# Recommendation model: embedding lookups, pairwise dot products, three-layer top network

A Trainium2 kernel in raw Bass, and a series of changes to it. Each change is traced through the code, then its result is given.

Thirteen small embedding tables are looked up by matmuls of split tables against one-hot matrices that the vector engine builds from broadcast ids; the other thirteen are gathered row by row from the gpsimd queue into six `gathered` slots and transposed on the tensor engine. Every result passes through a bank of `fill_ps` into `vec`, copied by the scalar or the vector engine. Gram matmuls on groups of four samples give the pairwise products, which are rearranged, turned and fed with the dense vector through two matmul layers and a final weighted sum into `y`. The scalar, vector and tensor engines walk the same list `STEPS`, and counting semaphores order the producers and consumers of every buffer. Semaphores such as `fill_copied_act`, `fill_made`, `piece_used` and `hot_made` also hold back the reuse of banks, pieces and slots.

## The inputs

The reference program's inputs, by name, type and shape:

~~~text
r_dense_proj: float32 [512, 128]
ids: int32 [512, 26]
tbl_0: float32 [1250, 128]
tbl_1: float32 [12500, 128]
tbl_2: float32 [1000, 128]
tbl_3: float32 [1000, 128]
tbl_4: float32 [1250, 128]
tbl_5: float32 [1250, 128]
tbl_6: float32 [1000, 128]
tbl_7: float32 [1000, 128]
tbl_8: float32 [1000, 128]
tbl_9: float32 [12500, 128]
tbl_10: float32 [125000, 128]
tbl_11: float32 [12500, 128]
tbl_12: float32 [1250, 128]
tbl_13: float32 [12500, 128]
tbl_14: float32 [12500, 128]
tbl_15: float32 [12500, 128]
tbl_16: float32 [1250, 128]
tbl_17: float32 [12500, 128]
tbl_18: float32 [12500, 128]
tbl_19: float32 [1000, 128]
tbl_20: float32 [1250, 128]
tbl_21: float32 [1000, 128]
tbl_22: float32 [1250, 128]
tbl_23: float32 [1000, 128]
tbl_24: float32 [1250, 128]
tbl_25: float32 [1000, 128]
W_top1: float32 [607, 512]
b_top1: float32 [512]
W_top2: float32 [512, 256]
b_top2: float32 [256]
W_top3: float32 [256, 1]
~~~

## The kernel

This version passes the check below.

~~~python
from contextlib import ExitStack
import concourse.bass as bass
from concourse import mybir
F32 = mybir.dt.float32
F32R = mybir.dt.float32r
I32 = mybir.dt.int32
ALU = mybir.AluOpType
ACT = mybir.ActivationFunctionType
P = 128
TILES = 4
D = 128
FEATURES = 26
VECS = FEATURES + 1
NPAIRS = VECS * (VECS - 1) // 2
S = 4
QUAD = P // S
GROUPS = P // S
UNIT = 8
UNITS = GROUPS // UNIT
GBANKS = 2
HID1, HID2 = 512, 256
HP = 125
ROUNDS = [[2], [3, 6], [7, 8], [19, 21], [23, 25], [0, 4], [5, 12]]
NK = [8, 8, 8, 8, 8, 10, 10]
NR = len(ROUNDS)
WIDE = 2
ONEHOT = [f for fs in ROUNDS for f in fs]
FIRST_OF = [sum(len(fs) for fs in ROUNDS[:r]) for r in range(NR)]
NH = len(ONEHOT)
MAXK = max(NK)
GATHERED = [f for f in range(FEATURES) if f not in ONEHOT]
BATCHES = [GATHERED[0:4], GATHERED[4:7], GATHERED[7:10], GATHERED[10:13]]
NB = len(BATCHES)
MAXB = max(len(b) for b in BATCHES)
PIECE = 2
PIECES = [(r, i) for r in range(NR) for i in range(NK[r] // PIECE)]
TSLOTS = 3
PSLOTS = 3
HOTS = PIECE * PSLOTS
GSLOTS = 6
FBANKS = 4
SLOT_OF = [0] + [f + 1 for f in GATHERED] + [f + 1 for f in ONEHOT]
FIRST_GATHERED = 1
FIRST_HOT = 1 + len(GATHERED)
HALF = VECS // 2
PAIR_COLS = HALF + 1
THIRDS = 3
THIRD = VECS // THIRDS
KROWS = THIRD * PAIR_COLS
def order_of_work():
    def gram(t, *units):
        return [("gram", t, u) for u in units]
    def batch(t, i):
        return [("batch", t, i)]
    def hot(r):
        return [("hot", r)]
    out = hot(0) + [("dense",)] + hot(1) + batch(0, 0) + batch(0, 1) + hot(2) + batch(0, 2) + batch(0, 3)
    out += hot(3) + batch(1, 0) + batch(1, 1) + hot(4) + batch(1, 2) + hot(5) + batch(1, 3) + batch(2, 0)
    out += hot(6) + batch(2, 1) + batch(2, 2) + gram(0, 0, 1, 2, 3)
    out += gram(1, 0) + batch(2, 3) + [("turn", 0)] + gram(1, 1) + [("l1", 0)] + gram(1, 2) + [("h1t", 0)]
    out += gram(1, 3) + [("l2", 0)] + gram(2, 0) + [("turn", 1)] + batch(3, 0) + gram(2, 1)
    out += [("l1", 1)] + gram(2, 2) + [("h1t", 1)] + batch(3, 1) + gram(2, 3) + [("l2", 1)] + batch(3, 2)
    out += [("turn", 2)] + batch(3, 3) + gram(3, 0) + [("l1", 2)] + gram(3, 1) + [("h1t", 2)] + gram(3, 2)
    out += [("l2", 2)] + gram(3, 3) + [("turn", 3), ("l1", 3), ("h1t", 3), ("l2", 3)]
    return out
STEPS = order_of_work()
FILLS = []
for step in STEPS:
    if step[0] == "hot":
        FILLS += [("fill", FIRST_OF[step[1]] + k) for k in range(len(ROUNDS[step[1]]))]
    elif step[0] in ("dense", "batch"):
        FILLS.append(step)
FILL_OF = {s: i for i, s in enumerate(FILLS)}
assert sorted(FILLS) == sorted([("dense",)] + [("fill", o) for o in range(NH)]
                               + [("batch", t, i) for t in range(TILES) for i in range(NB)])
LAST_FILL = [max(i for i, s in enumerate(FILLS) if s[0] != "batch" or s[1] == t) for t in range(TILES)]
BY_DVE = [s[0] == "batch" and i > FILL_OF["fill", NH - 1] for i, s in enumerate(FILLS)]
L2_BANK = FBANKS - 1
BANK_OF = [i % FBANKS if i <= FILL_OF["fill", NH - 1] else (i - FILL_OF["fill", NH - 1]) % (FBANKS - 1)
           for i in range(len(FILLS))]
FORMER = [max([j for j in range(i) if BANK_OF[j] == BANK_OF[i]], default=None) for i in range(len(FILLS))]
LAST_IN_L2 = max(i for i in range(len(FILLS)) if BANK_OF[i] == L2_BANK)
LANDS = [16 * sum(len(BATCHES[m % NB]) for m in range(n % GSLOTS, n + 1, GSLOTS)) for n in range(TILES * NB)]
def piece(r, i):
    return PIECES.index((r, i))
BC_LANDS = [16 * sum(len(ROUNDS[m]) for m in range(r % TSLOTS, r + 1, TSLOTS)) for r in range(NR)]
TABLE_LANDS = [2 * n for n in BC_LANDS]
def build(nc, ins, out):
    tables = [ins[f"tbl_{f}"] for f in range(FEATURES)]
    W1, W2 = ins["W_top1"], ins["W_top2"]
    assert all(tables[f].shape[0] == HP * NK[r] for r in range(NR) for f in ROUNDS[r])
    with ExitStack() as ctx:
        def sb(name, shape, dt):
            return ctx.enter_context(nc.sbuf_tensor(name, shape, dt))
        def sem(name):
            return ctx.enter_context(nc.semaphore(name))
        vec = sb("vec", [P, TILES, P, QUAD], F32)
        gathered = sb("gathered", [P, GSLOTS, MAXB, D], F32)
        dense = sb("dense", [P, TILES, D], F32)
        dense_t = sb("dense_t", [P, TILES, P], F32)
        ids_sb = sb("ids_sb", [P, TILES, FEATURES], I32)
        ident = sb("ident", [P, P], F32)
        row_id8_i = sb("row_id8_i", [P, 8], I32)
        row_id8 = sb("row_id8", [P, 8], F32)
        row_id10_i = sb("row_id10_i", [P, 10], I32)
        row_id10 = sb("row_id10", [P, 10], F32)
        tab_raw = sb("tab_raw", [P, TSLOTS, WIDE, MAXK * D], F32)
        ids_bc = sb("ids_bc", [P, TSLOTS, WIDE, TILES * P], I32)
        tab_hi = sb("tab_hi", [P, PSLOTS, WIDE, PIECE * D], F32R)
        tab_lo = sb("tab_lo", [P, PSLOTS, WIDE, PIECE * D], F32R)
        hot = sb("hot", [P, HOTS, WIDE, TILES * P], F32R)
        w1_raw = sb("w1_raw", [P, THIRDS, HID1], F32)
        w1_hi = sb("w1_hi", [P, THIRDS, HID1], F32R)
        w1_lo = sb("w1_lo", [P, THIRDS, HID1], F32R)
        w1_dense = sb("w1_dense", [P, HID1], F32)
        w1_second = sb("w1_second", [P, HID1], F32)
        w2_sb = sb("w2_sb", [P, 4, HID2], F32)
        b2_sb = sb("b2_sb", [1, HID2], F32)
        ones = sb("ones", [1, P], F32)
        ones_r = sb("ones_r", [1, P], F32R)
        b2_hi = sb("b2_hi", [1, HID2], F32R)
        b2_lo = sb("b2_lo", [1, HID2], F32R)
        w3_bc = sb("w3_bc", [P, HID2], F32)
        second = sb("second", [P, PAIR_COLS], I32)
        pairs = sb("pairs", [P, 2, PAIR_COLS, GROUPS], F32)
        by_sample = sb("by_sample", [P, 2, QUAD, PAIR_COLS], F32)
        turned_hi = sb("turned_hi", [P, 2, THIRDS, P], F32R)
        turned_lo = sb("turned_lo", [P, 2, THIRDS, P], F32R)
        h1 = sb("h1", [P, HID1], F32)
        h1t = sb("h1t", [P, 4, P], F32)
        y = sb("y", [P, TILES], F32)
        fill_ps = ctx.enter_context(nc.psum_tensor("fill_ps", [P, FBANKS, 512], F32))
        gram_ps = ctx.enter_context(nc.psum_tensor("gram_ps", [P, GBANKS, 512], F32))
        l1_ps = ctx.enter_context(nc.psum_tensor("l1_ps", [P, HID1], F32))
        turn_ps = ctx.enter_context(nc.psum_tensor("turn_ps", [P, 4, P], F32))
        l2_out = fill_ps[:, L2_BANK, 0:HID2]
        ids_landed = sem("ids_landed")
        dense_landed = sem("dense_landed")
        w1_landed = [sem(f"w1_landed{k}") for k in range(THIRDS)]
        dense_w1_landed = sem("dense_w1_landed")
        w2_landed = sem("w2_landed")
        w3_landed = sem("w3_landed")
        b2_landed = sem("b2_landed")
        second_landed = sem("second_landed")
        first_half_landed = sem("first_half_landed")
        table_landed = [sem(f"table_landed{i}") for i in range(TSLOTS)]
        bc_landed = [sem(f"bc_landed{i}") for i in range(TSLOTS)]
        batch_landed = [sem(f"batch_landed{i}") for i in range(GSLOTS)]
        ident_zeroed = sem("ident_zeroed")
        ident_made = sem("ident_made")
        row_ids_made = sem("row_ids_made")
        row_ids_cast = sem("row_ids_cast")
        pads_zeroed = sem("pads_zeroed")
        pairs_zeroed = sem("pairs_zeroed")
        bias_rows_set = sem("bias_rows_set")
        ones_set = sem("ones_set")
        tab_hi_made = sem("tab_hi_made")
        tab_lo_made = sem("tab_lo_made")
        hot_made = sem("hot_made")
        piece_used = sem("piece_used")
        fill_made = sem("fill_made")
        dense_turned = sem("dense_turned")
        fill_copied_act = sem("fill_copied_act")
        fill_copied_dve = sem("fill_copied_dve")
        gram_made = sem("gram_made")
        first_taken = sem("first_taken")
        second_taken = sem("second_taken")
        by_sample_made = sem("by_sample_made")
        turned = sem("turned")
        turned_hi_made = sem("turned_hi_made")
        turned_lo_made = sem("turned_lo_made")
        w1_summed = sem("w1_summed")
        w1_hi_made = sem("w1_hi_made")
        w1_lo_made = sem("w1_lo_made")
        b2_split = sem("b2_split")
        l1_made = sem("l1_made")
        h1_made = sem("h1_made")
        h1t_made = sem("h1t_made")
        h1t_copied = sem("h1t_copied")
        l2_made = sem("l2_made")
        y_made = sem("y_made")
        out_written = sem("out_written")
        def fill_copy(copy, step, bank):
            src = fill_ps[:, bank, :]
            if step[0] == "fill":
                return copy(vec[:, :, :, FIRST_HOT + step[1]].rearrange("p t (g s) -> p t g s", s=S),
                            src.rearrange("p (s g t) -> p t g s", t=TILES, s=S))
            if step[0] == "dense":
                return copy(vec[:, :, :, 0].rearrange("p t (g s) -> p t g s", s=S),
                            src.rearrange("p (t s g) -> p t g s", t=TILES, s=S))
            n = len(BATCHES[step[2]])
            first = FIRST_GATHERED + sum(len(b) for b in BATCHES[:step[2]])
            return copy(vec[:, step[1], :, first:first + n].rearrange("p (g s) n -> p n g s", s=S),
                        src[:, 0:n * P].rearrange("p (n s g) -> p n g s", n=n, s=S))
        def wait_copied(eng, i):
            n = sum(BY_DVE[:i + 1])
            eng.wait_ge(fill_copied_act, i + 1 - n)
            if n:
                eng.wait_ge(fill_copied_dve, n)
        def wait_piece_used(eng, c):
            r, i = PIECES[c]
            if i == NK[r] // PIECE - 1:
                eng.wait_ge(fill_made, FILL_OF["fill", FIRST_OF[r] + len(ROUNDS[r]) - 1] + 1)
            else:
                eng.wait_ge(piece_used, c + 1 - r)
        def gram_block(i, columns):
            return gram_ps[:, i % GBANKS, 0:UNIT * VECS].rearrange("p (g a) -> p a g", g=UNIT)[:, columns, :]
        def pair_block(t, u, columns):
            return pairs[:, t % 2, columns, UNIT * u:UNIT * (u + 1)]
        block = ctx.enter_context(nc.Block())
        @block.sync
        def _(sp):
            def load_tables(r):
                slot = r % TSLOTS
                if r >= TSLOTS:
                    sp.wait_ge(hot_made, PIECE * (piece(r - TSLOTS, 0) + NK[r - TSLOTS] // PIECE))
                for k, f in enumerate(ROUNDS[r]):
                    sp.dma_start(ids_bc[:, slot, k, :], ins["ids_t"][f:f + 1, :].to_broadcast([P, TILES * P])) \
                        .then_inc(bc_landed[slot], 16)
                if r >= TSLOTS:
                    sp.wait_ge(tab_lo_made, PIECE * (piece(r - TSLOTS, 0) + NK[r - TSLOTS] // PIECE))
                for k, f in enumerate(ROUNDS[r]):
                    src = tables[f].rearrange("(p k) d -> p (k d)", p=HP)
                    halves = [(0, NK[r] * D, table_landed[slot])]
                    if r == 0:
                        m = NK[0] // 2 * D
                        halves = [(0, m, first_half_landed), (m, 2 * m, table_landed[slot])]
                    for m, n, landed in halves:
                        for a, b in ((0, 112), (112, HP)):
                            sp.dma_start(tab_raw[a:b, slot, k, m:n], src[a:b, m:n]).then_inc(landed, 16)
            sp.dma_start(ids_sb[:], ins["ids"].rearrange("(q t) f -> q t f", t=TILES)).then_inc(ids_landed, 16)
            load_tables(0)
            load_tables(1)
            sp.dma_start(dense[:], ins["r_dense_proj"].rearrange("(q t) d -> q t d", t=TILES)) \
                .then_inc(dense_landed, 16)
            for r in range(2, NR):
                load_tables(r)
                if r == NR - 2:
                    for k in range(THIRDS):
                        sp.dma_start(w1_raw[:, k, :], ins["w1_pairs"][k]).then_inc(w1_landed[k], 16)
            sp.dma_start(w1_dense[:], W1[0:D, :]).then_inc(dense_w1_landed, 16)
            sp.dma_start(w1_second[:], W1[D + NPAIRS:D + NPAIRS + D, :]).then_inc(dense_w1_landed, 16)
            sp.dma_start(second[:], ins["second"]).then_inc(second_landed, 16)
            sp.dma_start(w2_sb[:], W2.rearrange("(k p) n -> p k n", p=P)).then_inc(w2_landed, 16)
            sp.dma_start(b2_sb[:], ins["b_top2"].rearrange("(a n) -> a n", a=1)).then_inc(b2_landed, 16)
            sp.dma_start(w3_bc[:], ins["W_top3"].rearrange("n o -> o n").to_broadcast([P, HID2])) \
                .then_inc(w3_landed, 16)
            sp.wait_ge(y_made, TILES)
            sp.dma_start(out.rearrange("(q t) o -> q (t o)", t=TILES), y[:]).then_inc(out_written, 16)
            sp.wait_ge(out_written, 16)
        @block.gpsimd
        def _(pool):
            nc.gpsimd.iota(row_id8_i[:], pattern=[[1, 8]], base=0, channel_multiplier=8).then_inc(row_ids_made, 1)
            nc.gpsimd.iota(row_id10_i[:], pattern=[[1, 10]], base=0, channel_multiplier=10) \
                .then_inc(row_ids_made, 1)
            nc.gpsimd.memset(ident[:], 0.0).then_inc(ident_zeroed, 1)
            pool.wait_ge(ident_zeroed, 1)
            nc.gpsimd.affine_select(out=ident[:], in_=ident[:], compare_op=ALU.not_equal, fill=1.0, base=0,
                                    pattern=[[-1, P]], channel_multiplier=1).then_inc(ident_made, 1)
            pool.wait_ge(ids_landed, 16)
            for t in range(TILES):
                for i in range(NB):
                    n = t * NB + i
                    if n >= GSLOTS:
                        pool.wait_ge(fill_made, FILL_OF["batch", (n - GSLOTS) // NB, (n - GSLOTS) % NB] + 1)
                    for j, f in enumerate(BATCHES[i]):
                        pool.indirect_dma_start(
                            out=gathered[:, n % GSLOTS, j, :], out_offset=None, in_=tables[f],
                            in_offset=bass.IndirectOffsetOnAxis(ap=ids_sb[:, t, f:f + 1], axis=0),
                        ).then_inc(batch_landed[n % GSLOTS], 16)
        @block.scalar
        def _(act):
            def split_piece(c):
                r, i = PIECES[c]
                if r == 0 and i == 0:
                    act.wait_ge(first_half_landed, 32)
                elif i == (NK[r] // PIECE // 2 if r == 0 else 0):
                    act.wait_ge(table_landed[r % TSLOTS], TABLE_LANDS[r])
                if c >= PSLOTS:
                    wait_piece_used(act, c - PSLOTS)
                n = len(ROUNDS[r])
                nc.scalar.copy(tab_hi[0:HP, c % PSLOTS, 0:n, :],
                               tab_raw[0:HP, r % TSLOTS, 0:n, PIECE * D * i:PIECE * D * (i + 1)]) \
                    .then_inc(tab_hi_made, 1)
            def copy_fill(i):
                act.wait_ge(fill_made, i + 1)
                if FILLS[i] == ("dense",):
                    nc.scalar.copy(dense_t[:], fill_ps[:, BANK_OF[i], :].rearrange("p (t q) -> p t q", t=TILES)) \
                        .then_inc(dense_turned, 1)
                fill_copy(nc.scalar.copy, FILLS[i], BANK_OF[i]).then_inc(fill_copied_act, 1)
            for c in range(PSLOTS):
                split_piece(c)
            for step in STEPS:
                kind = step[0]
                if kind == "hot":
                    r = step[1]
                    for i in range(NK[r] // PIECE - 1):
                        if piece(r, i) + PSLOTS < len(PIECES):
                            split_piece(piece(r, i) + PSLOTS)
                    for k in range(len(ROUNDS[r])):
                        copy_fill(FILL_OF["fill", FIRST_OF[r] + k])
                    if piece(r, NK[r] // PIECE - 1) + PSLOTS < len(PIECES):
                        split_piece(piece(r, NK[r] // PIECE - 1) + PSLOTS)
                    if r >= NR - THIRDS:
                        k = r - (NR - THIRDS)
                        act.wait_ge(w1_landed[k], 16)
                        nc.scalar.copy(w1_hi[:, k, :], w1_raw[:, k, :]).then_inc(w1_hi_made, 1)
                elif step in FILL_OF and not BY_DVE[FILL_OF[step]]:
                    copy_fill(FILL_OF[step])
                elif kind == "gram":
                    _, t, u = step
                    i = UNITS * t + u
                    act.wait_ge(gram_made, i + 1)
                    if i == 0:
                        act.wait_ge(pairs_zeroed, 1)
                    if t >= 2 and u == 0:
                        act.wait_ge(by_sample_made, t - 1)
                    nc.scalar.copy(pair_block(t, u, slice(0, PAIR_COLS)), gram_block(i, slice(HALF, VECS))) \
                        .then_inc(first_taken, 1)
                elif kind == "turn":
                    t = step[1]
                    act.wait_ge(turned, t + 1)
                    if t == 0:
                        act.wait_ge(bias_rows_set, 2)
                    if t >= 2:
                        act.wait_ge(l1_made, t - 1)
                    nc.scalar.copy(turned_hi[0:KROWS, t % 2, :, :], turn_ps[0:KROWS, 0:THIRDS, :]) \
                        .then_inc(turned_hi_made, 1)
                elif kind == "l1":
                    t = step[1]
                    act.wait_ge(l1_made, t + 1)
                    if t >= 1:
                        act.wait_ge(h1t_made, t)
                    nc.scalar.activation(h1[:], l1_ps[:], ACT.Relu).then_inc(h1_made, 1)
                elif kind == "h1t":
                    t = step[1]
                    act.wait_ge(h1t_made, t + 1)
                    if t >= 1:
                        act.wait_ge(l2_made, t)
                    nc.scalar.copy(h1t[:], turn_ps[:]).then_inc(h1t_copied, 1)
        @block.vector
        def _(dve):
            dve.wait_ge(row_ids_made, 2)
            nc.vector.tensor_copy(row_id8[:], row_id8_i[:]).then_inc(row_ids_cast, 1)
            nc.vector.tensor_copy(row_id10[:], row_id10_i[:]).then_inc(row_ids_cast, 1)
            nc.vector.memset(vec[:, :, :, VECS:QUAD], 0.0).then_inc(pads_zeroed, 1)
            dve.wait_ge(row_ids_cast, 2)
            for c, (r, i) in enumerate(PIECES):
                row_id, n, slot = row_id8 if NK[r] == 8 else row_id10, len(ROUNDS[r]), r % TSLOTS
                if i == 0:
                    dve.wait_ge(bc_landed[slot], BC_LANDS[r])
                if c >= PSLOTS:
                    wait_piece_used(dve, c - PSLOTS)
                for k in range(PIECE):
                    j = PIECE * i + k
                    nc.vector.tensor_scalar(hot[0:HP, (PIECE * c + k) % HOTS, 0:n, :], ids_bc[0:HP, slot, 0:n, :],
                                            row_id[0:HP, j:j + 1], None, ALU.is_equal).then_inc(hot_made, 1)
                    if k == 0:
                        dve.wait_ge(tab_hi_made, c + 1)
                    nc.vector.tensor_tensor(tab_lo[0:HP, c % PSLOTS, 0:n, k * D:(k + 1) * D],
                                            tab_raw[0:HP, slot, 0:n, j * D:(j + 1) * D],
                                            tab_hi[0:HP, c % PSLOTS, 0:n, k * D:(k + 1) * D].bitcast(F32),
                                            ALU.subtract).then_inc(tab_lo_made, 1)
            nc.vector.memset(pairs[:], 0.0).then_inc(pairs_zeroed, 1)
            nc.vector.memset(turned_hi[96:P, :, :, :].bitcast(F32), 1.0).then_inc(bias_rows_set, 1)
            nc.vector.memset(turned_lo[96:P, :, :, :].bitcast(F32), 0.0).then_inc(bias_rows_set, 1)
            nc.vector.memset(ones[:], 1.0).then_inc(ones_set, 1)
            dve.wait_ge(dense_w1_landed, 32)
            nc.vector.tensor_tensor(w1_dense[:], w1_dense[:], w1_second[:], ALU.add).then_inc(w1_summed, 1)
            dve.wait_ge(ones_set, 1)
            dve.wait_ge(b2_landed, 16)
            nc.vector.tensor_copy(ones_r[:], ones[:]).then_inc(b2_split, 1)
            nc.vector.tensor_copy(b2_hi[:], b2_sb[:]).then_inc(b2_split, 1)
            dve.wait_ge(b2_split, 2)
            nc.vector.tensor_tensor(b2_lo[:], b2_sb[:], b2_hi[:].bitcast(F32), ALU.subtract).then_inc(b2_split, 1)
            for k in range(THIRDS):
                dve.wait_ge(w1_hi_made, k + 1)
                nc.vector.tensor_tensor(w1_lo[:, k, :], w1_raw[:, k, :], w1_hi[:, k, :].bitcast(F32),
                                        ALU.subtract).then_inc(w1_lo_made, 1)
            dve.wait_ge(second_landed, 16)
            for step in STEPS:
                kind = step[0]
                if step in FILL_OF and BY_DVE[FILL_OF[step]]:
                    i = FILL_OF[step]
                    dve.wait_ge(fill_made, i + 1)
                    fill_copy(nc.vector.tensor_copy, step, BANK_OF[i]).then_inc(fill_copied_dve, 1)
                elif kind == "gram":
                    _, t, u = step
                    i = UNITS * t + u
                    dve.wait_ge(first_taken, i + 1)
                    nc.vector.copy_predicated(pair_block(t, u, slice(0, HALF)),
                                              second[:, 0:HALF].unsqueeze(2).to_broadcast([P, HALF, UNIT]),
                                              gram_block(i, slice(0, HALF))).then_inc(second_taken, 1)
                    if u == UNITS - 1:
                        dve.wait_ge(second_taken, i + 1)
                        if t >= 2:
                            dve.wait_ge(turned, t - 1)
                        nc.vector.transpose(by_sample[:, t % 2, :, :].rearrange("p n a -> p a n"),
                                            pairs[:, t % 2, :, :]) \
                            .then_inc(by_sample_made, 1)
                elif kind == "turn":
                    t = step[1]
                    dve.wait_ge(turned_hi_made, t + 1)
                    if t == 0:
                        dve.wait_ge(bias_rows_set, 2)
                    if t >= 2:
                        dve.wait_ge(l1_made, t - 1)
                    nc.vector.tensor_tensor(turned_lo[0:KROWS, t % 2, :, :], turn_ps[0:KROWS, 0:THIRDS, :],
                                            turned_hi[0:KROWS, t % 2, :, :].bitcast(F32), ALU.subtract) \
                        .then_inc(turned_lo_made, 1)
                elif kind == "l2":
                    t = step[1]
                    dve.wait_ge(l2_made, t + 1)
                    if t == 0:
                        dve.wait_ge(w3_landed, 16)
                    nc.vector.scalar_tensor_tensor(out=l2_out, in0=l2_out, scalar=0.0,
                                                   in1=w3_bc[:], op0=ALU.max, op1=ALU.mult,
                                                   accum_out=y[:, t:t + 1]).then_inc(y_made, 1)
        @block.tensor
        def _(pe):
            for step in STEPS:
                kind = step[0]
                if kind == "hot":
                    r = step[1]
                    n, fills = len(ROUNDS[r]), [FILL_OF["fill", FIRST_OF[r] + k] for k in range(len(ROUNDS[r]))]
                    for i in range(NK[r] // PIECE):
                        c, last_piece = piece(r, i), i == NK[r] // PIECE - 1
                        for f in range(n):
                            if i == 0 and FORMER[fills[f]] is not None:
                                wait_copied(pe, FORMER[fills[f]])
                            into = fill_ps[:, BANK_OF[fills[f]], :]
                            for k in range(PIECE):
                                if f == 0:
                                    pe.wait_ge(hot_made, PIECE * c + k + 1)
                                    pe.wait_ge(tab_lo_made, PIECE * c + k + 1)
                                first, last = i == 0 and k == 0, last_piece and k == PIECE - 1
                                one_hot = hot[0:HP, (PIECE * c + k) % HOTS, f, :]
                                nc.tensor.matmul(into, tab_hi[0:HP, c % PSLOTS, f, k * D:(k + 1) * D], one_hot,
                                                 start=first, stop=False)
                                used = nc.tensor.matmul(into, tab_lo[0:HP, c % PSLOTS, f, k * D:(k + 1) * D],
                                                        one_hot, start=False, stop=last)
                            if last_piece:
                                used.then_inc(fill_made, 1)
                            elif f == n - 1:
                                used.then_inc(piece_used, 1)
                elif kind in ("dense", "batch"):
                    i = FILL_OF[step]
                    into = fill_ps[:, BANK_OF[i], :]
                    if FORMER[i] is not None:
                        wait_copied(pe, FORMER[i])
                    if kind == "dense":
                        pe.wait_ge(ident_made, 1)
                        pe.wait_ge(dense_landed, 16)
                        vectors = [dense[:, t, :] for t in range(TILES)]
                    else:
                        n = step[1] * NB + step[2]
                        pe.wait_ge(batch_landed[n % GSLOTS], LANDS[n])
                        vectors = [gathered[:, n % GSLOTS, j, :] for j in range(len(BATCHES[step[2]]))]
                    for j, v in enumerate(vectors):
                        last = nc.tensor.transpose(into[:, j * P:(j + 1) * P], v, ident[:])
                    last.then_inc(fill_made, 1)
                elif kind == "gram":
                    _, t, u = step
                    i = UNITS * t + u
                    if i == 0:
                        pe.wait_ge(pads_zeroed, 1)
                    if u == 0:
                        wait_copied(pe, LAST_FILL[t])
                    if i >= GBANKS:
                        pe.wait_ge(second_taken, i - GBANKS + 1)
                    for g in range(UNIT):
                        for s in range(S):
                            own = vec[:, t, S * (UNIT * u + g) + s, :]
                            last = nc.tensor.matmul(
                                gram_ps[QUAD * s:QUAD * (s + 1), i % GBANKS, g * VECS:(g + 1) * VECS],
                                own, own[:, 0:VECS], start=True, stop=True)
                    last.then_inc(gram_made, 1)
                elif kind == "turn":
                    t = step[1]
                    pe.wait_ge(by_sample_made, t + 1)
                    if t >= 1:
                        pe.wait_ge(h1t_copied, t)
                    for k in range(THIRDS):
                        last = nc.tensor.transpose(turn_ps[0:KROWS, k, :],
                                                   by_sample[:, t % 2, THIRD * k:THIRD * (k + 1), :]
                                                   .rearrange("p n a -> p (n a)"), ident[:])
                    last.then_inc(turned, 1)
                elif kind == "l1":
                    t = step[1]
                    if t == 0:
                        pe.wait_ge(w1_summed, 1)
                        pe.wait_ge(dense_turned, 1)
                        pe.wait_ge(w1_hi_made, THIRDS)
                        pe.wait_ge(w1_lo_made, THIRDS)
                    else:
                        pe.wait_ge(h1_made, t)
                    nc.tensor.matmul(l1_ps[:], dense_t[:, t, :], w1_dense[:], start=True, stop=False)
                    pe.wait_ge(turned_hi_made, t + 1)
                    for k in range(THIRDS):
                        nc.tensor.matmul(l1_ps[:], turned_hi[:, t % 2, k, :], w1_hi[:, k, :], start=False, stop=False)
                        nc.tensor.matmul(l1_ps[:], turned_hi[:, t % 2, k, :], w1_lo[:, k, :], start=False, stop=False)
                    pe.wait_ge(turned_lo_made, t + 1)
                    for k in range(THIRDS):
                        last = nc.tensor.matmul(l1_ps[:], turned_lo[:, t % 2, k, :], w1_hi[:, k, :], start=False,
                                                stop=(k == THIRDS - 1))
                    last.then_inc(l1_made, 1)
                elif kind == "h1t":
                    t = step[1]
                    pe.wait_ge(h1_made, t + 1)
                    pe.wait_ge(turned_lo_made, t + 1)
                    for k in range(4):
                        last = nc.tensor.transpose(turn_ps[:, k, :], h1[:, k * P:(k + 1) * P], ident[:])
                    last.then_inc(h1t_made, 1)
                elif kind == "l2":
                    t = step[1]
                    if t == 0:
                        pe.wait_ge(b2_split, 3)
                        pe.wait_ge(w2_landed, 16)
                        wait_copied(pe, LAST_IN_L2)
                    else:
                        pe.wait_ge(y_made, t)
                    nc.tensor.matmul(l2_out, ones_r[:], b2_hi[:], start=True, stop=False)
                    nc.tensor.matmul(l2_out, ones_r[:], b2_lo[:], start=False, stop=False)
                    pe.wait_ge(h1t_copied, t + 1)
                    for k in range(4):
                        last = nc.tensor.matmul(l2_out, h1t[:, k, :], w2_sb[:, k, :],
                                                start=False, stop=(k == 3))
                    last.then_inc(l2_made, 1)
def takes_second(n, k):
    return k < HALF and k < n <= k + HALF
def second_columns(np):
    own = np.zeros((QUAD, PAIR_COLS), np.int32)
    for n in range(VECS):
        for k in range(PAIR_COLS):
            own[n, k] = takes_second(n, k)
    return np.tile(own, (S, 1))
def pair_rows(np, w1, b1):
    laid = np.zeros((THIRDS, P, w1.shape[1]), w1.dtype)
    row_of = {}
    for m in range(VECS):
        for n in range(m + 1, VECS):
            row_of[m, n] = D + len(row_of)
    for n in range(VECS):
        for k in range(PAIR_COLS):
            m = k if takes_second(n, k) else k + HALF
            if 1 <= (n - m) % VECS <= HALF:
                a, b = sorted((SLOT_OF[m], SLOT_OF[n]))
                laid[n // THIRD, PAIR_COLS * (n % THIRD) + k] = w1[row_of.pop((a, b))]
    assert not row_of
    laid[0, KROWS] = b1
    return laid
def kernel(**inputs):
    import numpy as np
    import concourse.bacc as bacc
    from concourse.bass_utils import run_bass_kernel_spmd as run
    nc = bacc.Bacc("TRN2", target_bir_lowering=False, num_devices=1)
    arrays, aps = {}, {}
    laid_out = {name: np.ascontiguousarray(a) for name, a in inputs.items()}
    laid_out["ids_t"] = np.ascontiguousarray(laid_out["ids"].T)
    laid_out["w1_pairs"] = pair_rows(np, laid_out["W_top1"], laid_out["b_top1"])
    laid_out["second"] = second_columns(np)
    for name, a in laid_out.items():
        arrays[f"in_{name}"] = a
        aps[name] = nc.dram_tensor(f"in_{name}", a.shape, mybir.dt.from_np(a.dtype), kind="ExternalInput").ap()
    out = nc.dram_tensor("out_y", (TILES * P, 1), F32, kind="ExternalOutput").ap()
    build(nc, aps, out)
    r = run(nc, [arrays], core_ids=[0])
    return r.results[0]["out_y"]
~~~

## The check

Each version is built for the chip and then run in the instruction-level simulator with its race detector on. The run must end, and the outputs must be finite and agree with the reference within bounds. A version can fail by a data race (a PSUM bank conflict among them), a semaphore race, a deadlock, NaN or inf, wrong values, a read of memory that it has not written, or a refusal by the build. The simulator fills memory that was never written with NaN and refuses most reads of bytes that still belong to an earlier tile.

## Change 1, to the kernel above

~~~diff
--- before.py
+++ after.py
@@ -20,8 +20,8 @@
 GBANKS = 2
 HID1, HID2 = 512, 256
 HP = 125
-ROUNDS = [[2], [3, 6], [7, 8], [19, 21], [23, 25], [0, 4], [5, 12]]
-NK = [8, 8, 8, 8, 8, 10, 10]
+ROUNDS = [[2], [3], [6], [7, 8], [19, 21], [23, 25], [0, 4], [5, 12]]
+NK = [8, 8, 8, 8, 8, 8, 10, 10]
 NR = len(ROUNDS)
 WIDE = 2
 ONEHOT = [f for fs in ROUNDS for f in fs]
@@ -54,16 +54,19 @@
         return [("batch", t, i)]
     def hot(r):
         return [("hot", r)]
-    out = hot(0) + [("dense",)] + hot(1) + batch(0, 0) + batch(0, 1) + hot(2) + batch(0, 2) + batch(0, 3)
-    out += hot(3) + batch(1, 0) + batch(1, 1) + hot(4) + batch(1, 2) + hot(5) + batch(1, 3) + batch(2, 0)
-    out += hot(6) + batch(2, 1) + batch(2, 2) + gram(0, 0, 1, 2, 3)
-    out += gram(1, 0) + batch(2, 3) + [("turn", 0)] + gram(1, 1) + [("l1", 0)] + gram(1, 2) + [("h1t", 0)]
-    out += gram(1, 3) + [("l2", 0)] + gram(2, 0) + [("turn", 1)] + batch(3, 0) + gram(2, 1)
+    out = hot(0) + hot(1) + batch(0, 0) + hot(2) + [("dense",)] + batch(0, 1) + hot(3) + batch(0, 2) + batch(0, 3)
+    out += hot(4) + batch(1, 0) + hot(5) + batch(1, 1) + batch(1, 2) + hot(6) + batch(1, 3) + batch(2, 0)
+    out += hot(7) + batch(2, 1) + gram(0, 0, 1, 2, 3)
+    out += gram(1, 0) + batch(2, 2) + [("turn", 0)] + gram(1, 1) + [("l1", 0)] + gram(1, 2) + [("h1t", 0)]
+    out += batch(2, 3) + gram(1, 3) + [("l2", 0)] + gram(2, 0) + [("turn", 1)] + batch(3, 0) + gram(2, 1)
     out += [("l1", 1)] + gram(2, 2) + [("h1t", 1)] + batch(3, 1) + gram(2, 3) + [("l2", 1)] + batch(3, 2)
     out += [("turn", 2)] + batch(3, 3) + gram(3, 0) + [("l1", 2)] + gram(3, 1) + [("h1t", 2)] + gram(3, 2)
     out += [("l2", 2)] + gram(3, 3) + [("turn", 3), ("l1", 3), ("h1t", 3), ("l2", 3)]
     return out
 STEPS = order_of_work()
+AFTER_GRAM = {(2, 3, 0): 1, (2, 3, 1): 2, (2, 3, 2): 4, (3, 0, 0): 5, (3, 0, 1): 6, (3, 1, 0): 7, (3, 1, 2): 8,
+              (3, 2, 1): 10, (3, 3, 1): 11}
+AFTER_L1 = {(3, 0, 3): 1, (3, 2, 2): 2}
 FILLS = []
 for step in STEPS:
     if step[0] == "hot":
@@ -190,8 +193,8 @@
                             src.rearrange("p (t s g) -> p t g s", t=TILES, s=S))
             n = len(BATCHES[step[2]])
             first = FIRST_GATHERED + sum(len(b) for b in BATCHES[:step[2]])
-            return copy(vec[:, step[1], :, first:first + n].rearrange("p (g s) n -> p n g s", s=S),
-                        src[:, 0:n * P].rearrange("p (n s g) -> p n g s", n=n, s=S))
+            return copy(vec[:, step[1], :, first:first + n].rearrange("p (g s) n -> p g s n", s=S),
+                        src[:, 0:n * P].rearrange("p (n s g) -> p g s n", n=n, s=S))
         def wait_copied(eng, i):
             n = sum(BY_DVE[:i + 1])
             eng.wait_ge(fill_copied_act, i + 1 - n)
@@ -221,20 +224,16 @@
                     sp.wait_ge(tab_lo_made, PIECE * (piece(r - TSLOTS, 0) + NK[r - TSLOTS] // PIECE))
                 for k, f in enumerate(ROUNDS[r]):
                     src = tables[f].rearrange("(p k) d -> p (k d)", p=HP)
-                    halves = [(0, NK[r] * D, table_landed[slot])]
-                    if r == 0:
-                        m = NK[0] // 2 * D
-                        halves = [(0, m, first_half_landed), (m, 2 * m, table_landed[slot])]
-                    for m, n, landed in halves:
-                        for a, b in ((0, 112), (112, HP)):
-                            sp.dma_start(tab_raw[a:b, slot, k, m:n], src[a:b, m:n]).then_inc(landed, 16)
+                    first = NK[0] // 2 * D if r == 0 else 0
+                    for a, b in ((0, 112), (112, HP)):
+                        sp.dma_start(tab_raw[a:b, slot, k, first:NK[r] * D], src[a:b, first:]) \
+                            .then_inc(table_landed[slot], 16)
             sp.dma_start(ids_sb[:], ins["ids"].rearrange("(q t) f -> q t f", t=TILES)).then_inc(ids_landed, 16)
-            load_tables(0)
-            load_tables(1)
-            sp.dma_start(dense[:], ins["r_dense_proj"].rearrange("(q t) d -> q t d", t=TILES)) \
-                .then_inc(dense_landed, 16)
-            for r in range(2, NR):
+            for r in range(NR):
                 load_tables(r)
+                if r == TSLOTS - 1:
+                    sp.dma_start(dense[:], ins["r_dense_proj"].rearrange("(q t) d -> q t d", t=TILES)) \
+                        .then_inc(dense_landed, 16)
                 if r == NR - 2:
                     for k in range(THIRDS):
                         sp.dma_start(w1_raw[:, k, :], ins["w1_pairs"][k]).then_inc(w1_landed[k], 16)
@@ -264,12 +263,21 @@
                     if n >= GSLOTS:
                         pool.wait_ge(fill_made, FILL_OF["batch", (n - GSLOTS) // NB, (n - GSLOTS) % NB] + 1)
                     for j, f in enumerate(BATCHES[i]):
+                        if (t, i, j) in AFTER_GRAM:
+                            pool.wait_ge(gram_made, AFTER_GRAM[t, i, j])
+                        if (t, i, j) in AFTER_L1:
+                            pool.wait_ge(l1_made, AFTER_L1[t, i, j])
                         pool.indirect_dma_start(
                             out=gathered[:, n % GSLOTS, j, :], out_offset=None, in_=tables[f],
                             in_offset=bass.IndirectOffsetOnAxis(ap=ids_sb[:, t, f:f + 1], axis=0),
                         ).then_inc(batch_landed[n % GSLOTS], 16)
         @block.scalar
         def _(act):
+            half = NK[0] // 2 * D
+            for a, b in ((0, 112), (112, HP)):
+                act.dma_start(tab_raw[a:b, 0, 0, 0:half],
+                              tables[ONEHOT[0]].rearrange("(p k) d -> p (k d)", p=HP)[a:b, 0:half]) \
+                    .then_inc(first_half_landed, 16)
             def split_piece(c):
                 r, i = PIECES[c]
                 if r == 0 and i == 0:
~~~

The change splits the one-hot rounds differently, moves the dense step behind `batch(0, 0)`, issues the first half-table load from the scalar queue, reorders `fill_copy`'s batch axes, and adds `gram_made` and `l1_made` waits before some gathers. Two things are to be checked: whether every added gather wait can be met by earlier tensor-engine steps, and whether `ident` is ordered before the first transpose that reads it.

`gram_made` and `l1_made` rise by one per gram or l1 step. Seven gram steps stand before `batch(2, 3)`, which waits for 1, 2 and 4; nine, with one l1 step, before `batch(3, 0)` (5 and 6, l1 1); eleven before `batch(3, 1)` (7 and 8); twelve, with two l1 steps, before the last two batches (10 and 11, l1 2). Every batch ahead of a releasing step is gathered before the held gather, so the counts are reached.

The `affine_select` that finishes `ident` raises `ident_made`, and `pe.wait_ge(ident_made, 1)` stands under `if kind == "dense":`. The steps now begin `hot(0) + hot(1) + batch(0, 0) + hot(2)`, so `batch(0, 0)` transposes first, waiting for `batch_landed[0]` at 64. Its gathers are issued behind `pool.wait_ge(ident_zeroed, 1)`, which covers the memset. The Trainium skill, "GPSIMD Engine Reference", states that completion gates what waits on an instruction's semaphore and does not hold back the next Pool instruction. Those transposes read `ident` unordered against the `affine_select`, a data race.

Verdict: it fails with a data race.

Result: the version failed with a data race.

~~~text
RaceCondition: Single-core race (core 0)
READ(ident) without proper synchronization with prior op WRITE(ident) which is Pool instruction #9, but this READ is only synchronized with Pool instructions through #8.
Prior Instruction I-121 :  PL TensorScalarAffineSelect out=[dt.float32@ident_set:[[128, 128], [1, 128]]] in=[R[Pool_val_1065353216_122], dt.float32@ident_set:[[128, 128], [1, 128]]] base=0 pattern=[[-1, 128]] channel_multiplier=1 compare_op=AluOpType.not_equal fill_value=nan  update:S[ident_made]++1
Current Instruction I-879 :  PE Matmult wait:S[batch_landed0]>=64 out=[dt.float32@fill_ps_set+1024:[[2048, 128], [1, 128]]] in=[dt.float32@ident_set:[[128, 128], [1, 128]], dt.float32@gathered_set:[[3072, 128], [1, 128]]] start_tensor_calc=True stop_tensor_calc=True is_transpose=True tile_size=(128, 128) tile_position=(0, 0) 
~~~

## Change 2, to the kernel above

~~~diff
--- before.py
+++ after.py
@@ -20,8 +20,8 @@
 GBANKS = 2
 HID1, HID2 = 512, 256
 HP = 125
-ROUNDS = [[2], [3, 6], [7, 8], [19, 21], [23, 25], [0, 4], [5, 12]]
-NK = [8, 8, 8, 8, 8, 10, 10]
+ROUNDS = [[2], [3], [6], [7, 8], [19, 21], [23, 25], [0, 4], [5, 12]]
+NK = [8, 8, 8, 8, 8, 8, 10, 10]
 NR = len(ROUNDS)
 WIDE = 2
 ONEHOT = [f for fs in ROUNDS for f in fs]
@@ -54,16 +54,19 @@
         return [("batch", t, i)]
     def hot(r):
         return [("hot", r)]
-    out = hot(0) + [("dense",)] + hot(1) + batch(0, 0) + batch(0, 1) + hot(2) + batch(0, 2) + batch(0, 3)
-    out += hot(3) + batch(1, 0) + batch(1, 1) + hot(4) + batch(1, 2) + hot(5) + batch(1, 3) + batch(2, 0)
-    out += hot(6) + batch(2, 1) + batch(2, 2) + gram(0, 0, 1, 2, 3)
-    out += gram(1, 0) + batch(2, 3) + [("turn", 0)] + gram(1, 1) + [("l1", 0)] + gram(1, 2) + [("h1t", 0)]
-    out += gram(1, 3) + [("l2", 0)] + gram(2, 0) + [("turn", 1)] + batch(3, 0) + gram(2, 1)
+    out = hot(0) + hot(1) + batch(0, 0) + hot(2) + [("dense",)] + batch(0, 1) + hot(3) + batch(0, 2) + batch(0, 3)
+    out += hot(4) + batch(1, 0) + hot(5) + batch(1, 1) + batch(1, 2) + hot(6) + batch(1, 3) + batch(2, 0)
+    out += hot(7) + batch(2, 1) + gram(0, 0, 1, 2, 3)
+    out += gram(1, 0) + batch(2, 2) + [("turn", 0)] + gram(1, 1) + [("l1", 0)] + gram(1, 2) + [("h1t", 0)]
+    out += batch(2, 3) + gram(1, 3) + [("l2", 0)] + gram(2, 0) + [("turn", 1)] + batch(3, 0) + gram(2, 1)
     out += [("l1", 1)] + gram(2, 2) + [("h1t", 1)] + batch(3, 1) + gram(2, 3) + [("l2", 1)] + batch(3, 2)
     out += [("turn", 2)] + batch(3, 3) + gram(3, 0) + [("l1", 2)] + gram(3, 1) + [("h1t", 2)] + gram(3, 2)
     out += [("l2", 2)] + gram(3, 3) + [("turn", 3), ("l1", 3), ("h1t", 3), ("l2", 3)]
     return out
 STEPS = order_of_work()
+AFTER_GRAM = {(2, 3, 0): 1, (2, 3, 1): 2, (2, 3, 2): 4, (3, 0, 0): 5, (3, 0, 1): 6, (3, 1, 0): 7, (3, 1, 2): 8,
+              (3, 2, 1): 10, (3, 3, 1): 11}
+AFTER_L1 = {(3, 0, 3): 1, (3, 2, 2): 2}
 FILLS = []
 for step in STEPS:
     if step[0] == "hot":
@@ -221,20 +224,16 @@
                     sp.wait_ge(tab_lo_made, PIECE * (piece(r - TSLOTS, 0) + NK[r - TSLOTS] // PIECE))
                 for k, f in enumerate(ROUNDS[r]):
                     src = tables[f].rearrange("(p k) d -> p (k d)", p=HP)
-                    halves = [(0, NK[r] * D, table_landed[slot])]
-                    if r == 0:
-                        m = NK[0] // 2 * D
-                        halves = [(0, m, first_half_landed), (m, 2 * m, table_landed[slot])]
-                    for m, n, landed in halves:
-                        for a, b in ((0, 112), (112, HP)):
-                            sp.dma_start(tab_raw[a:b, slot, k, m:n], src[a:b, m:n]).then_inc(landed, 16)
+                    first = NK[0] // 2 * D if r == 0 else 0
+                    for a, b in ((0, 112), (112, HP)):
+                        sp.dma_start(tab_raw[a:b, slot, k, first:NK[r] * D], src[a:b, first:]) \
+                            .then_inc(table_landed[slot], 16)
             sp.dma_start(ids_sb[:], ins["ids"].rearrange("(q t) f -> q t f", t=TILES)).then_inc(ids_landed, 16)
-            load_tables(0)
-            load_tables(1)
-            sp.dma_start(dense[:], ins["r_dense_proj"].rearrange("(q t) d -> q t d", t=TILES)) \
-                .then_inc(dense_landed, 16)
-            for r in range(2, NR):
+            for r in range(NR):
                 load_tables(r)
+                if r == TSLOTS - 1:
+                    sp.dma_start(dense[:], ins["r_dense_proj"].rearrange("(q t) d -> q t d", t=TILES)) \
+                        .then_inc(dense_landed, 16)
                 if r == NR - 2:
                     for k in range(THIRDS):
                         sp.dma_start(w1_raw[:, k, :], ins["w1_pairs"][k]).then_inc(w1_landed[k], 16)
@@ -264,12 +263,21 @@
                     if n >= GSLOTS:
                         pool.wait_ge(fill_made, FILL_OF["batch", (n - GSLOTS) // NB, (n - GSLOTS) % NB] + 1)
                     for j, f in enumerate(BATCHES[i]):
+                        if (t, i, j) in AFTER_GRAM:
+                            pool.wait_ge(gram_made, AFTER_GRAM[t, i, j])
+                        if (t, i, j) in AFTER_L1:
+                            pool.wait_ge(l1_made, AFTER_L1[t, i, j])
                         pool.indirect_dma_start(
                             out=gathered[:, n % GSLOTS, j, :], out_offset=None, in_=tables[f],
                             in_offset=bass.IndirectOffsetOnAxis(ap=ids_sb[:, t, f:f + 1], axis=0),
                         ).then_inc(batch_landed[n % GSLOTS], 16)
         @block.scalar
         def _(act):
+            half = NK[0] // 2 * D
+            for a, b in ((0, 112), (112, HP)):
+                act.dma_start(tab_raw[a:b, 0, 0, 0:half],
+                              tables[ONEHOT[0]].rearrange("(p k) d -> p (k d)", p=HP)[a:b, 0:half]) \
+                    .then_inc(first_half_landed, 16)
             def split_piece(c):
                 r, i = PIECES[c]
                 if r == 0 and i == 0:
@@ -418,6 +426,7 @@
                                                    accum_out=y[:, t:t + 1]).then_inc(y_made, 1)
         @block.tensor
         def _(pe):
+            pe.wait_ge(ident_made, 1)
             for step in STEPS:
                 kind = step[0]
                 if kind == "hot":
@@ -449,7 +458,6 @@
                     if FORMER[i] is not None:
                         wait_copied(pe, FORMER[i])
                     if kind == "dense":
-                        pe.wait_ge(ident_made, 1)
                         pe.wait_ge(dense_landed, 16)
                         vectors = [dense[:, t, :] for t in range(TILES)]
                     else:
~~~

The change regroups the one-hot rounds, reorders the steps, moves the first half-table load to the scalar queue, gates some gathers on `gram_made` and `l1_made`, and puts the `ident_made` wait at the tensor program's start. Two things are to be checked: whether that wait orders `ident` before every transpose without blocking its producer, and whether each gated gather's count is reached by steps not needing that gather.

Pool's program opens with two iotas, the memset of `ident`, a wait for its own `ident_zeroed`, and the `affine_select` that raises `ident_made` to 1. The wait for `ids_landed` and all gathers come later, and none of these opening lines waits on the tensor engine. `pe.wait_ge(ident_made, 1)` is the first line of the tensor program, in front of the loop holding the dense, batch, turn and h1t transposes, so it covers them all and closes no circle.

Each gram step adds 1 to `gram_made`. Seven precede `batch(2, 3)`, held for at most 4; nine precede `batch(3, 0)`, held for 6 and for `l1_made` 1 from `("l1", 0)`; eleven precede `batch(3, 1)`, held for 8; twelve precede the last two, held for 10 and 11 and for `l1_made` 2. The batches in front of a releasing step are gathered before the held gather.

The scalar queue's two loads raise `first_half_landed` to 32, and sync's part of that table starts at column 512, so the writes are disjoint.

Verdict: it passes the check.

Result: the version passed the check.

## Change 3, on top of change 2

~~~diff
--- before.py
+++ after.py
@@ -193,8 +193,8 @@
                             src.rearrange("p (t s g) -> p t g s", t=TILES, s=S))
             n = len(BATCHES[step[2]])
             first = FIRST_GATHERED + sum(len(b) for b in BATCHES[:step[2]])
-            return copy(vec[:, step[1], :, first:first + n].rearrange("p (g s) n -> p n g s", s=S),
-                        src[:, 0:n * P].rearrange("p (n s g) -> p n g s", n=n, s=S))
+            return copy(vec[:, step[1], :, first:first + n].rearrange("p (g s) n -> p g s n", s=S),
+                        src[:, 0:n * P].rearrange("p (n s g) -> p g s n", n=n, s=S))
         def wait_copied(eng, i):
             n = sum(BY_DVE[:i + 1])
             eng.wait_ge(fill_copied_act, i + 1 - n)
@@ -263,10 +263,6 @@
                     if n >= GSLOTS:
                         pool.wait_ge(fill_made, FILL_OF["batch", (n - GSLOTS) // NB, (n - GSLOTS) % NB] + 1)
                     for j, f in enumerate(BATCHES[i]):
-                        if (t, i, j) in AFTER_GRAM:
-                            pool.wait_ge(gram_made, AFTER_GRAM[t, i, j])
-                        if (t, i, j) in AFTER_L1:
-                            pool.wait_ge(l1_made, AFTER_L1[t, i, j])
                         pool.indirect_dma_start(
                             out=gathered[:, n % GSLOTS, j, :], out_offset=None, in_=tables[f],
                             in_offset=bass.IndirectOffsetOnAxis(ap=ids_sb[:, t, f:f + 1], axis=0),
~~~

The change iterates the batch branch of `fill_copy` as `p g s n` on both sides and drops the `AFTER_GRAM` and `AFTER_L1` waits before the gathers. Two things are to be checked: whether source and destination in `fill_copy` still pair the same vector and sample, and whether the remaining `fill_made` wait alone protects each `gathered` slot from being overwritten before its transposes have read it.

The source of a batch copy is `n * P` columns grouped `(n s g)`: vector n of sample `32s + g` sits at column `128n + 32s + g`. The destination puts it at position `4g + s`, slot `first + n`. Both sides name the same axes, formerly as `p n g s` and now as `p g s n`. Only the order in which elements are visited differs; each pair (sample, vector) still meets its own place.

Batch number n uses slot `n % GSLOTS`, so with six slots n follows n - 6; the first six meet fresh slots. `fill_made` rises once per fill, in the order of `FILLS`, on that fill's last matmul or transpose. Batch (3, 0) is number 12 and follows (1, 2), which is fill 16, so it waits for 17. The Trainium skill, "TensorE: Matmul & The Clock Gate", states that matmuls complete in program order. The count 17 therefore means all three transposes of (1, 2) have finished reading. A gather writes `gathered` only, and this wait covers it.

Verdict: it passes the check.

Result: the version passed the check.

## Change 4, on top of change 2

~~~diff
--- before.py
+++ after.py
@@ -193,8 +193,8 @@
                             src.rearrange("p (t s g) -> p t g s", t=TILES, s=S))
             n = len(BATCHES[step[2]])
             first = FIRST_GATHERED + sum(len(b) for b in BATCHES[:step[2]])
-            return copy(vec[:, step[1], :, first:first + n].rearrange("p (g s) n -> p n g s", s=S),
-                        src[:, 0:n * P].rearrange("p (n s g) -> p n g s", n=n, s=S))
+            return copy(vec[:, step[1], :, first:first + n].rearrange("p (g s) n -> p g s n", s=S),
+                        src[:, 0:n * P].rearrange("p (n s g) -> p g s n", n=n, s=S))
         def wait_copied(eng, i):
             n = sum(BY_DVE[:i + 1])
             eng.wait_ge(fill_copied_act, i + 1 - n)
@@ -224,16 +224,20 @@
                     sp.wait_ge(tab_lo_made, PIECE * (piece(r - TSLOTS, 0) + NK[r - TSLOTS] // PIECE))
                 for k, f in enumerate(ROUNDS[r]):
                     src = tables[f].rearrange("(p k) d -> p (k d)", p=HP)
-                    first = NK[0] // 2 * D if r == 0 else 0
-                    for a, b in ((0, 112), (112, HP)):
-                        sp.dma_start(tab_raw[a:b, slot, k, first:NK[r] * D], src[a:b, first:]) \
-                            .then_inc(table_landed[slot], 16)
+                    halves = [(0, NK[r] * D, table_landed[slot])]
+                    if r == 0:
+                        m = NK[0] // 2 * D
+                        halves = [(0, m, first_half_landed), (m, 2 * m, table_landed[slot])]
+                    for m, n, landed in halves:
+                        for a, b in ((0, 112), (112, HP)):
+                            sp.dma_start(tab_raw[a:b, slot, k, m:n], src[a:b, m:n]).then_inc(landed, 16)
             sp.dma_start(ids_sb[:], ins["ids"].rearrange("(q t) f -> q t f", t=TILES)).then_inc(ids_landed, 16)
-            for r in range(NR):
+            load_tables(0)
+            load_tables(1)
+            sp.dma_start(dense[:], ins["r_dense_proj"].rearrange("(q t) d -> q t d", t=TILES)) \
+                .then_inc(dense_landed, 16)
+            for r in range(2, NR):
                 load_tables(r)
-                if r == TSLOTS - 1:
-                    sp.dma_start(dense[:], ins["r_dense_proj"].rearrange("(q t) d -> q t d", t=TILES)) \
-                        .then_inc(dense_landed, 16)
                 if r == NR - 2:
                     for k in range(THIRDS):
                         sp.dma_start(w1_raw[:, k, :], ins["w1_pairs"][k]).then_inc(w1_landed[k], 16)
~~~

The change reorders the batch axes in `fill_copy` and restores the sync queue's two-half load of round 0 and earlier dense load, keeping the scalar queue's half-table load. Two things are to be checked: whether `fill_copy` pairs the same elements on both sides, and whether a `first_half_landed` count of 32 means all writes to the first half of `tab_raw` slot 0 have landed before `split_piece` reads it.

The batch copy reads column `128n + 32s + g` and writes position `4g + s`, slot `first + n`; both sides are now walked as `p g s n`, so each vector and sample still pair.

Round 0's restored `halves` make sync load columns 0 to 511 of `tab_raw` slot 0, rows 0 to 111 and 112 to 124, on `first_half_landed`. The scalar queue opens with two loads of the same rows and columns on the same semaphore. `load_tables(0)` waits for nothing, since `r >= TSLOTS` is false, and the scalar loads wait for nothing either. The Trainium skill, "DMA: Bandwidth & Descriptors", states that queue placement does not order DMAs and that the completion semaphore does. So two queues write the same bytes unordered, a data race.

A second fault follows at the read. Four loads give 64 increments against a wait of 32; two loads of rows 0 to 111 can fill it while rows 112 to 124 have not landed. The colliding writes are issued before that read, so they are met first.

Verdict: it fails with a data race.

Result: the version failed with a data race.

~~~text
RaceCondition: Single-core race (core 0)
WRITE(tab_raw) without proper synchronization with prior op WRITE(tab_raw) that updates first_half_landed to 16, but this WRITE only waited on first_half_landed >= 0. Both are SDMA packets (numbered per (queue, engine) ring, over the whole run, in the order their producers registered them): prior is packets on HWDGE queue of Activation (qActDynamicHW) engines 0,1,2,3,4,5,6,7,8,9,10,11,12,13,14,15 (#0 on engine 0); current is packets on HWDGE queue of SP (qSPDynamicHW) engines 0,1,2,3,4,5,6,7,8,9,10,11,12,13,14,15 (#2 on engine 0): different DMA queues, and nothing but a waited semaphore orders [cut]
[cut]
~~~

## Change 5, on top of change 3

~~~diff
--- before.py
+++ after.py
@@ -263,6 +263,10 @@
                     if n >= GSLOTS:
                         pool.wait_ge(fill_made, FILL_OF["batch", (n - GSLOTS) // NB, (n - GSLOTS) % NB] + 1)
                     for j, f in enumerate(BATCHES[i]):
+                        if (t, i, j) in AFTER_GRAM:
+                            pool.wait_ge(gram_made, AFTER_GRAM[t, i, j])
+                        if (t, i, j) in AFTER_L1:
+                            pool.wait_ge(l1_made, AFTER_L1[t, i, j])
                         pool.indirect_dma_start(
                             out=gathered[:, n % GSLOTS, j, :], out_offset=None, in_=tables[f],
                             in_offset=bass.IndirectOffsetOnAxis(ap=ids_sb[:, t, f:f + 1], axis=0),
@@ -454,6 +458,7 @@
                     if FORMER[i] is not None:
                         wait_copied(pe, FORMER[i])
                     if kind == "dense":
+                        pe.wait_ge(ident_made, 1)
                         pe.wait_ge(dense_landed, 16)
                         vectors = [dense[:, t, :] for t in range(TILES)]
                     else:
~~~

The change puts `gram_made` and `l1_made` waits back before some gathers and adds an `ident_made` wait in the dense step beside the one at the tensor program's start. Two things are to be checked: whether both `ident_made` waits are met by the single increment, and whether each `AFTER_GRAM` and `AFTER_L1` count is reached by tensor-engine steps that do not depend on the gather being held.

The `affine_select` raises `ident_made` once, to 1. Both lines are `pe.wait_ge(ident_made, 1)`, a test for at least 1 that leaves the value standing. The first opens the tensor program; the only wait ahead of the select on Pool is for `ident_zeroed`, raised by Pool's own memset, so the tensor engine is released. When the dense step reaches the second line the value is already 1 and it passes.

The gathers of `batch(2, 3)` wait for gram counts 1, 2 and 4, all from tile 0, whose four gram steps follow `batch(2, 1)`. Counts 5, 6 and 7 and `l1_made` 1 come from tile 1's first three units and `("l1", 0)`, all in front of `batch(2, 3)`; they hold gathers of `batch(3, 0)` and `batch(3, 1)`. Count 8 comes right after `batch(2, 3)` and holds (3, 1, 2). Counts 10 and 11 and `l1_made` 2 come between `batch(3, 0)` and `batch(3, 1)` and hold gathers of the last two batches. Every releasing step precedes the batch it releases.

Verdict: it passes the check.

Result: the version passed the check.

## Change 6, to the kernel above

~~~diff
--- before.py
+++ after.py
@@ -449,7 +449,6 @@
                     if FORMER[i] is not None:
                         wait_copied(pe, FORMER[i])
                     if kind == "dense":
-                        pe.wait_ge(ident_made, 1)
                         pe.wait_ge(dense_landed, 16)
                         vectors = [dense[:, t, :] for t in range(TILES)]
                     else:
~~~

The change removes the `ident_made` wait from the tensor engine's dense step and leaves the other waits as they were. Two things are to be checked: whether the dense transposes are still ordered after the `affine_select` that finishes `ident`, and whether the later batch, turn and h1t transposes have their own ordering after that write through the semaphores they wait on.

The dense step comes second, after `hot(0)`. Before its first transpose the tensor engine has waited for `hot_made` and `tab_lo_made` up to 8 and for `dense_landed` at 16; it is fill 1, with `FORMER` None. The vector engine raises `hot_made` behind `dve.wait_ge(row_ids_made, 2)`, which covers Pool's two iotas. Sync issues the dense load before any wait of its own. The order that reaches the tensor engine from Pool thus ends at the second iota, while the memset and the `affine_select` that finishes `ident` come after it. The dense transposes read `ident` unordered against that write.

`batch(0, 0)` waits for `batch_landed[0]` at 64. Its gathers are issued behind `pool.wait_ge(ident_zeroed, 1)`, which covers the memset; the `affine_select` raises `ident_made` instead. The turn and h1t steps wait for `by_sample_made`, `h1t_copied`, `h1_made` and `turned_lo_made`, raised by vector and scalar work on these fills. They inherit the same gap, but dense stands first in the list, so the data race is met there.

Verdict: it fails with a data race.

Result: the version failed with a data race.

~~~text
RaceCondition: Single-core race (core 0)
READ(ident) without proper synchronization with prior op WRITE(ident) which is Pool instruction #9, but this READ is only synchronized with Pool instructions through #7.
Prior Instruction I-121 :  PL TensorScalarAffineSelect out=[dt.float32@ident_set:[[128, 128], [1, 128]]] in=[R[Pool_val_1065353216_122], dt.float32@ident_set:[[128, 128], [1, 128]]] base=0 pattern=[[-1, 128]] channel_multiplier=1 compare_op=AluOpType.not_equal fill_value=nan  update:S[ident_made]++1
Current Instruction I-800 :  PE Matmult wait:S[dense_landed]>=16 out=[dt.float32@fill_ps_set+512:[[2048, 128], [1, 128]]] in=[dt.float32@ident_set:[[128, 128], [1, 128]], dt.float32@dense_set:[[512, 128], [1, 128]]] start_tensor_calc=True stop_tensor_calc=True is_transpose=True tile_size=(128, 128) tile_position=(0, 0) 
~~~

## Change 7, on top of change 3

~~~diff
--- before.py
+++ after.py
@@ -263,6 +263,10 @@
                     if n >= GSLOTS:
                         pool.wait_ge(fill_made, FILL_OF["batch", (n - GSLOTS) // NB, (n - GSLOTS) % NB] + 1)
                     for j, f in enumerate(BATCHES[i]):
+                        if (t, i, j) in AFTER_GRAM:
+                            pool.wait_ge(gram_made, AFTER_GRAM[t, i, j])
+                        if (t, i, j) in AFTER_L1:
+                            pool.wait_ge(l1_made, AFTER_L1[t, i, j])
                         pool.indirect_dma_start(
                             out=gathered[:, n % GSLOTS, j, :], out_offset=None, in_=tables[f],
                             in_offset=bass.IndirectOffsetOnAxis(ap=ids_sb[:, t, f:f + 1], axis=0),
~~~

The change puts waits on `gram_made` and `l1_made`, with counts from `AFTER_GRAM` and `AFTER_L1`, before selected gathers in the gpsimd program. Two things are to be checked: whether every such count is reached by gram and l1 steps standing before the batch that needs the held gather, and whether the gathers queued behind a held one are not needed by the steps that release it.

Every gram step raises `gram_made` by one and every l1 step raises `l1_made` by one. In the tensor engine's list seven gram steps precede `batch(2, 3)`, which asks for 4; nine precede `batch(3, 0)`, which asks for 6; eleven precede `batch(3, 1)`, which asks for 8; twelve precede `batch(3, 2)` and `batch(3, 3)`, which ask for 10 and 11. One l1 step precedes `batch(3, 0)` and two precede `batch(3, 2)`, matching 1 and 2.

A held Pool wait also holds all later gathers. Counts 1 to 4 are reached behind `batch(2, 1)`, and the first held gather is (2, 3, 0). Counts 5 to 7 and the first l1 step need nothing past `batch(2, 2)`, and their holders start at (3, 0, 0). Count 8 follows `batch(2, 3)` and holds (3, 1, 2). Counts 10 and 11 and the second l1 step follow `batch(3, 0)` and hold from (3, 2, 1) on. In each case the batches needed were issued earlier. The scalar and vector engines walk the same list, so their copies follow the same order and no circle closes.

Verdict: it passes the check.

Result: the version passed the check.
